# A change to a kernel

A Trainium2 kernel in Tile for eight cores. Each change is traced through the code before it is run; then its result is given, and at the end why.

## The reference

~~~python
import numpy as np
import jax
import jax.numpy as jnp
def _softmax(x, axis=-1):
    return jax.nn.softmax(x, axis=axis)
def _gelu(x):
    return jax.nn.gelu(x, approximate=True)
def _silu(x):
    return jax.nn.silu(x)
def _sigmoid(x):
    return jax.nn.sigmoid(x)
def _layernorm(x, axis=-1, eps=1e-05):
    m = jnp.mean(x, axis=axis, keepdims=True)
    v = jnp.var(x, axis=axis, keepdims=True)
    return (x - m) / jnp.sqrt(v + eps)
def _scatter_add(tgt, idx, src, axis=0):
    return tgt.at[idx].add(src)
def _segment_sum(src, seg, n):
    return jax.ops.segment_sum(src, seg, n)
kernel_name = 'mk_cond_resid_d2_seqx_r8_57bb48'
def setup_float32(seed: int=0):
    np.random.seed(seed)
    _w = jnp.asarray
    def _rec_inputs():
        import jax
        import jax.numpy as jnp
        _rk = jax.random.key(0)
        x = -0.0002071 + 1 * jax.random.normal(jax.random.fold_in(_rk, 1), (128, 32, 128), jnp.float32)
        _lenS = 32 - jax.random.randint(jax.random.fold_in(_rk, 7), (128,), 0, max(1, 32 // 4) + 1, jnp.int32)
        _lenS2 = 32 - jax.random.randint(jax.random.fold_in(_rk, 8), (128,), 0, max(1, 32 // 4) + 1, jnp.int32)
        cond_8 = jax.random.uniform(jax.random.fold_in(_rk, 11), (128, 8), jnp.float32, 0.0, 0.983423)
        return (x, cond_8)
    x, cond_8 = _rec_inputs()
    def _L0_cond_setup():
        import jax, jax.numpy as jnp
        import numpy as np
        R = 16
        ALPHA = 32.0
        SCALING = ALPHA / R
        key = jax.random.key(0)
        ks = jax.random.split(key, 6)
        B, T, C, O, E = (16, 1500, 128, 128, 8)
        x = jax.random.normal(ks[0], (B, T, C), dtype=jnp.float32)
        w = jax.random.uniform(ks[1], (B, E), dtype=jnp.float32)
        W_base = jax.random.normal(ks[2], (O, C), dtype=jnp.float32) * 0.02
        b_base = jax.random.normal(ks[3], (O,), dtype=jnp.float32) * 0.02
        As = jax.random.normal(ks[4], (E, R, C), dtype=jnp.float32) * 0.02
        Bs = jax.random.normal(ks[5], (E, O, R), dtype=jnp.float32) * 0.02
        return {'x': x, 'w': w, 'W_base': W_base, 'b_base': b_base, 'As': As, 'Bs': Bs}
    _L0_cond_all = _L0_cond_setup()
    _L0_cond_in = {k: v for k, v in _L0_cond_all.items() if k in ('W_base', 'b_base', 'As', 'Bs')}
    del _L0_cond_all
    def _L1_cond_setup():
        import jax, jax.numpy as jnp
        import numpy as np
        TOP_K = 2
        NUM_MOE_LAYERS = 12
        def _gemma_mlp(x, gate_w, up_w, down_w):
            g = jnp.einsum('bsh,hi->bsi', x, gate_w)
            u = jnp.einsum('bsh,hi->bsi', x, up_w)
            return jnp.einsum('bsi,ih->bsh', jax.nn.gelu(g, approximate=True) * u, down_w)
        key = jax.random.key(0)
        ks = jax.random.split(key, 8)
        B, S, H, I, E = (32, 32, 128, 512, 8)
        std = 0.02
        return {'x': jax.random.normal(ks[0], (B, S, H), jnp.float32), 'router_logits': jax.random.normal(ks[1], (B, E), jnp.float32), 'skill_gate': jax.random.normal(ks[2], (E, H, I), jnp.float32) * std, 'skill_up': jax.random.normal(ks[3], (E, H, I), jnp.float32) * std, 'skill_down': jax.random.normal(ks[4], (E, I, H), jnp.float32) * std, 'shared_gate': jax.random.normal(ks[5], (H, I), jnp.float32) * std, 'shared_up': jax.random.normal(ks[6], (H, I), jnp.float32) * std, 'shared_down': jax.random.normal(ks[7], (I, H), jnp.float32) * std}
    _L1_cond_all = _L1_cond_setup()
    _L1_cond_in = {k: v for k, v in _L1_cond_all.items() if k in ('skill_gate', 'skill_up', 'skill_down', 'shared_gate', 'shared_up', 'shared_down')}
    del _L1_cond_all
    return {'x': x, 'cond_8': cond_8, 'L0_cond_W_base': _L0_cond_in['W_base'], 'L0_cond_b_base': _L0_cond_in['b_base'], 'L0_cond_As': _L0_cond_in['As'], 'L0_cond_Bs': _L0_cond_in['Bs'], 'L1_cond_skill_gate': _L1_cond_in['skill_gate'], 'L1_cond_skill_up': _L1_cond_in['skill_up'], 'L1_cond_skill_down': _L1_cond_in['skill_down'], 'L1_cond_shared_gate': _L1_cond_in['shared_gate'], 'L1_cond_shared_up': _L1_cond_in['shared_up'], 'L1_cond_shared_down': _L1_cond_in['shared_down']}
def reference_float32(x, cond_8, L0_cond_W_base, L0_cond_b_base, L0_cond_As, L0_cond_Bs, L1_cond_skill_gate, L1_cond_skill_up, L1_cond_skill_down, L1_cond_shared_gate, L1_cond_shared_up, L1_cond_shared_down):
    import jax
    import jax.numpy as jnp
    def _L0_cond_ref(x, w, W_base, b_base, As, Bs):
        import jax, jax.numpy as jnp
        import numpy as np
        R = 16
        ALPHA = 32.0
        SCALING = ALPHA / R
        out = jnp.einsum('btc,oc->bto', x, W_base) + b_base
        h = jnp.einsum('btc,erc->bter', x, As)
        lora = jnp.einsum('bter,eor,be->bto', h, Bs, w)
        return out + lora * SCALING
    def _L1_cond_ref(x, router_logits, skill_gate, skill_up, skill_down, shared_gate, shared_up, shared_down):
        import jax, jax.numpy as jnp
        import numpy as np
        TOP_K = 2
        NUM_MOE_LAYERS = 12
        def _gemma_mlp(x, gate_w, up_w, down_w):
            g = jnp.einsum('bsh,hi->bsi', x, gate_w)
            u = jnp.einsum('bsh,hi->bsi', x, up_w)
            return jnp.einsum('bsi,ih->bsh', jax.nn.gelu(g, approximate=True) * u, down_w)
        B = x.shape[0]
        E = skill_gate.shape[0]
        rw = jax.nn.softmax(router_logits.astype(jnp.float32), axis=-1)
        w, sel = jax.lax.top_k(rw, TOP_K)
        w = w / w.sum(axis=-1, keepdims=True)
        w = w.astype(x.dtype)
        scale = 1.0 / NUM_MOE_LAYERS
        w = scale * w + (1.0 - scale) * jax.lax.stop_gradient(w)
        dense_w = jnp.zeros((B, E), x.dtype).at[jnp.arange(B)[:, None], sel].add(w)
        def step(acc, params):
            g, u, d, we = params
            return (acc + we[:, None, None] * _gemma_mlp(x, g, u, d), None)
        out, _ = jax.lax.scan(step, jnp.zeros_like(x), (skill_gate, skill_up, skill_down, dense_w.T))
        out = out + _gemma_mlp(x, shared_gate, shared_up, shared_down)
        return out
    x = x + _L0_cond_ref(x, cond_8, L0_cond_W_base, L0_cond_b_base, L0_cond_As, L0_cond_Bs)
    x = x + _L1_cond_ref(x, cond_8, L1_cond_skill_gate, L1_cond_skill_up, L1_cond_skill_down, L1_cond_shared_gate, L1_cond_shared_up, L1_cond_shared_down)
    return x
_drawn_inputs = setup_float32
def setup_float32(seed=0):
    import zlib
    import numpy as np
    out = dict(_drawn_inputs(seed))
    spreads = {}
    factors = {'L0_cond_b_base': 2.833,
     'L1_cond_skill_gate': 6.463,
     'L1_cond_skill_up': 6.396,
     'L1_cond_skill_down': 6.392,
     'L1_cond_shared_gate': 4.607,
     'L1_cond_shared_up': 4.525,
     'L1_cond_shared_down': 4.523}
    for name, (base, spread) in spreads.items():
        noise = np.random.default_rng([zlib.crc32(name.encode()), seed]).standard_normal(out[name].shape)
        drawn = base * np.exp(spread * noise) if base else spread * noise
        out[name] = jnp.asarray(drawn.astype(out[name].dtype))
    for name, factor in factors.items():
        out[name] = (out[name] * factor).astype(out[name].dtype)
    return out
def setup_inputs():
    return {k: jnp.asarray(v).astype(jnp.bfloat16) for k, v in setup_float32(0).items()}
def reference(**inputs):
    out = reference_float32(**{k: v.astype(jnp.float32) for k, v in inputs.items()})
    return jax.tree.map(lambda v: v.astype(jnp.bfloat16), out)
~~~

## The kernel

This version passes the check below.

~~~python
from contextlib import ExitStack
import ml_dtypes
import numpy as np
import concourse.bass as bass
import concourse.tile as tile
from concourse import mybir
from concourse.dve_ops import TENSOR_TENSOR_REDUCE
from concourse.libnrt import PhysicalAddress
from concourse.masks import make_identity
from concourse.replica_groups import get_dma_mask_from_physical, logical_to_physical_core_id
BF = mybir.dt.bfloat16
F32 = mybir.dt.float32
I32 = mybir.dt.int32
U32 = mybir.dt.uint32
U16 = mybir.dt.uint16
ACT = mybir.ActivationFunctionType
ALU = mybir.AluOpType
AX = mybir.AxisListType
ET = mybir.EngineType
R8 = ("core_b", "core_a", "hbm")
SLOT = [0, 1, 4, 5, 2, 3, 6, 7]
def input_shard_spec():
    return {"x": (R8, None, None), "cond_8": (R8, None)}
def _table():
    t = np.zeros((16, 321), np.float32)
    t[:, 177:193] = np.eye(16)
    for s in range(16):
        t[s, 0:128] = 16.0 * ((np.arange(128) % 16) == s)
        t[s, 128:144] = s < np.arange(16)
        t[s, 128 + s] = -100.0
        t[s, 144] = s
        t[s, 193:321] = (np.arange(128) // 8) == s
    t[:, 145:153] = np.arange(8)
    t[:, 153:161] = 16 * np.arange(8) + 100
    t[:, 161:177] = np.arange(16) - 100
    return t.astype(ml_dtypes.bfloat16)
def kernel(tc: tile.TileContext, ins: dict, outs: list) -> None:
    nc = tc.nc
    out = outs[0]
    x, cond = ins["x"], ins["cond_8"]
    table = nc.inline_tensor(_table(), name="route_table")
    with (
        tc.sbuf_pool(name="const", bufs=1) as cp,
        tc.sbuf_pool(name="wts", bufs=1) as wp,
        tc.sbuf_pool(name="act", bufs=1) as ap,
        tc.sbuf_pool(name="work", bufs=5) as kp,
        tc.psum_pool(name="pg", bufs=3) as pg,
        tc.psum_pool(name="pu", bufs=3) as pu,
        tc.psum_pool(name="py", bufs=2) as py,
        tc.manual_schedule(),
        ExitStack() as es,
    ):
        xtok = ap.tile([128, 4, 128], BF, name="xtok")
        nc.sync.dma_start(out=xtok[:].rearrange("p j f -> p (j f)"),
                          in_=x[:, :, :].rearrange("s t f -> (s t f)").rearrange("(p f) -> p f", p=128))
        as_ = cp.tile([128, 128], BF, name="as_")
        nc.sync.dma_start(out=as_[:], in_=ins["L0_cond_As"][:, :, :].rearrange("e r c -> (e r) c"))
        cond16 = cp.tile([16, 8], BF, name="cond16")
        nc.scalar.dma_start(out=cond16[:], in_=cond[:, :])
        bs = cp.tile([128, 8, 16], BF, name="bs")
        nc.scalar.dma_start(out=bs[:], in_=ins["L0_cond_Bs"][:, :, :].rearrange("e o r -> o e r"))
        nc.scalar.preload_act_table(ACT.Gelu_apprx_tanh)
        ct = cp.tile([16, 321], BF, name="ct")
        nc.gpsimd.dma_start(out=ct[:], in_=table[:, :])
        wb = cp.tile([128, 128], BF, name="wb")
        nc.gpsimd.dma_start(out=wb[:], in_=ins["L0_cond_W_base"][:, :])
        bb = cp.tile([128, 1], BF, name="bb")
        nc.gpsimd.dma_start(out=bb[:], in_=ins["L0_cond_b_base"][:].rearrange("(p o) -> p o", o=1))
        ident = cp.tile([128, 128], BF, name="ident")
        make_identity(nc, ident[:])
        sg = wp.tile([128, 512], BF, name="sg")
        su = wp.tile([128, 512], BF, name="su")
        sd = wp.tile([128, 4, 128], BF, name="sd")
        WG = [wp.tile([128, 2, 512], BF, name=f"wg{j}") for j in range(4)]
        WU = [wp.tile([128, 2, 512], BF, name=f"wu{j}") for j in range(4)]
        WD = [wp.tile([128, 2, 4, 128], BF, name=f"wd{j}") for j in range(4)]
        def ldg(t, n, j):
            nc.sync.dma_start(out=t[j][:], in_=ins[n][2 * j:2 * j + 2].rearrange("e h i -> h e i"))
        def ldd(j):
            (nc.gpsimd if j == 3 else nc.sync).dma_start(out=WD[j][:].rearrange("p e c h -> p e (c h)"),
                              in_=ins["L1_cond_skill_down"][2 * j:2 * j + 2].rearrange("e (p c) h -> p e (c h)", c=4))
        nc.sync.dma_start(out=sg[:], in_=ins["L1_cond_shared_gate"][:, :])
        ldg(WG, "L1_cond_skill_gate", 0)
        nc.sync.dma_start(out=su[:], in_=ins["L1_cond_shared_up"][:, :])
        ldg(WU, "L1_cond_skill_up", 0)
        ldd(0)
        for j in range(1, 4):
            ldg(WG, "L1_cond_skill_gate", j)
            ldg(WU, "L1_cond_skill_up", j)
            if j < 3:
                ldd(j)
        zz = cp.tile([128, 512], BF, name="zz")
        nc.vector.memset(zz[:], 0.0)
        oneb = cp.tile([16, 128], BF, name="oneb")
        nc.vector.memset(oneb[:], 1.0)
        ci = [cp.tile([128, 2], U16, name=f"ci{b}") for b in range(4)]
        for t in ci[2:]:
            nc.vector.memset(t[:], 0)
        xbuf = ap.tile([128, 1024 + 512 + 1024], BF, name="xbuf")
        nc.gpsimd.memset(xbuf[:, 0:1024].bitcast(F32), 0.0)
        nc.gpsimd.memset(xbuf[:, 1536:2560].bitcast(F32), 0.0)
        nc.gpsimd.dma_start(out=sd[:], in_=ins["L1_cond_shared_down"][:, :].rearrange("(p c) h -> p c h", c=4))
        x1T = xbuf[:, 1024:1536]
        ypad0 = ap.tile([128, 1056], BF, name="ypad0")
        yr = [ap.tile([128, m * 32], BF, name=f"y{b}") for b, m in enumerate((65, 34, 17, 17))]
        ypad1 = ap.tile([128, 1056], BF, name="ypad1")
        nc.vector.memset(ypad0[:].bitcast(F32), 0.0)
        nc.vector.memset(yr[0][:].bitcast(F32), 0.0)
        PIECES = [(1, 1, 0), (4, 2, 0), (2, 2, 0), (6, 2, 0), (1, 1, 1), (4, 2, 1), (2, 2, 1), (6, 2, 1)]
        got = [ap.tile([128, m, 256], BF, name=f"got{s0}{h}") for s0, m, h in PIECES]
        wm = pu.tile([128, 512], F32, name="wm", tag="u")
        def warm(n, w=512):
            for i in range(n):
                nc.tensor.matmul(wm[:, 0:w], lhsT=zz[:, 0:128], rhs=zz[:, 0:w], start=True, stop=True)
        warm(5)
        regs = {}
        for en, vs in ((nc.tensor, (1,)), (nc.scalar, (1,)), (nc.vector, (1,))):
            regs[en.engine] = {v: en.to_reg(v) for v in vs}
        cf = cp.tile([16, 8], F32, name="cf")
        nc.vector.tensor_copy(cf[:], cond16[:])
        crep = cp.tile([16, 8, 16], BF, name="crep")
        nc.vector.tensor_copy(crep[:], cond16[:].unsqueeze(2).to_broadcast([16, 8, 16]))
        m8 = cp.tile([16, 8], F32, name="m8")
        nc.vector.max(out=m8[:], in_=cf[:])
        ix = cp.tile([16, 8], U32, name="ix")
        nc.vector.max_index(out=ix[:], in_max=m8[:], in_values=cf[:])
        tps = [pg.tile([128, 2, 128], BF, name=f"tp{i}", tag="g") for i in range(2)]
        tqa = pg.tile([128, 128], BF, name="tqa", tag="g")
        pr = py.tile([128, 512], F32, name="pr", tag="y")
        main = [py.tile([128, 2, 128], F32, name="main0", tag="y")]
        l0w = [cp.tile([128, 128], BF, name=f"l0w{i}") for i in range(3)]
        xTt = [ap.tile([128, 2, 128], BF, name=f"xT{i}") for i in range(2)]
        xTh = [t[:].rearrange("p j t -> p (j t)") for t in xTt]
        for j in range(2):
            nc.tensor.transpose(tps[0][:, j, :], xtok[:, j, :], ident[:])
        nc.tensor.transpose(tqa[:], as_[:], ident[:])
        for j in range(2):
            nc.tensor.transpose(tps[1][:, j, :], xtok[:, 2 + j, :], ident[:])
        nc.tensor.matmul(pr[:, 16:32], lhsT=crep[:].rearrange("s e r -> s (e r)"), rhs=ident[0:16, 0:16], start=True, stop=True)
        def l0_x(j):
            nc.tensor.matmul(main[0][:, j, :], lhsT=xtok[:, j, :], rhs=ident[:], start=(j == 0), stop=False, skip_group_check=True)
        l0_x(0)
        nc.vector.tensor_copy(xTt[0][:], tps[0][:])
        nc.scalar.copy(l0w[0][:], tqa[:])
        nc.scalar.copy(xTt[1][:], tps[1][:])
        w2 = cp.tile([128, 16], F32, name="w2")
        nc.vector.tensor_scalar_mul(w2[:], pr[:, 16:32], 2.0)
        ixr = cp.tile([16, 2], F32, name="ixr")
        nc.vector.tensor_copy(ixr[:], ix[:, 0:2])
        ixf = cp.tile([16, 2], F32, name="ixf")
        nc.vector.tensor_tensor(out=ixf[:, 0:1], in0=ixr[:, 0:1], in1=ixr[:, 1:2], op=ALU.min)
        nc.vector.tensor_tensor(out=ixf[:, 1:2], in0=ixr[:, 0:1], in1=ixr[:, 1:2], op=ALU.max)
        tqw = pu.tile([128, 128], BF, name="tqw", tag="u")
        ph = [pu.tile([128, 512], F32, name=f"ph{i}", tag="u") for i in range(2)]
        tqb = pg.tile([128, 128], BF, name="tqb", tag="g")
        main.append(pg.tile([128, 2, 128], F32, name="main1", tag="g"))
        for i in range(2):
            nc.tensor.matmul(ph[i][:, 0:256], lhsT=l0w[0][:], rhs=xTh[i], start=True, stop=True)
            if i == 0:
                nc.tensor.transpose(tqw[:], wb[:], ident[:])
                nc.scalar.copy(l0w[1][:], tqw[:])
        l0_x(1)
        nc.tensor.transpose(tqb[:], bs[:].rearrange("o e r -> o (e r)"), ident[:])
        nc.scalar.copy(l0w[2][:], tqb[:])
        hts = [ap.tile([128, 2, 16, 8], BF, name=f"hts{i}") for i in range(2)]
        def lora(i):
            nc.vector.tensor_tensor(out=hts[i][:], in0=ph[i][:, 0:256].rearrange("p (j s t) -> p j s t", j=2, t=8),
                                    in1=w2[:].unsqueeze(1).unsqueeze(3).to_broadcast([128, 2, 16, 8]), op=ALU.mult)
        lora(0)
        lt = cp.tile([16, 2], F32, name="lt")
        mk = cp.tile([16, 2, 8], BF, name="mk")
        nc.vector.tensor_tensor(out=mk[:], in0=ct[:, 145:153].unsqueeze(1).to_broadcast([16, 2, 8]),
                                in1=ixf[:].unsqueeze(2).to_broadcast([16, 2, 8]), op=ALU.is_equal)
        lora(1)
        nc.vector.tensor_tensor(out=lt[:, 0:1], in0=ixr[:, 0:1], in1=ixr[:, 1:2], op=ALU.is_lt)
        mm = cp.tile([16, 8], BF, name="mm")
        nc.gpsimd.tensor_add(mm[:], mk[:, 0, :], mk[:, 1, :])
        d01 = cp.tile([16, 2], F32, name="d01")
        nc.gpsimd.tensor_sub(d01[:, 0:1], m8[:, 0:1], m8[:, 1:2])
        nc.gpsimd.tensor_sub(d01[:, 1:2], m8[:, 1:2], m8[:, 0:1])
        nc.gpsimd.tensor_scalar(out=lt[:, 1:2], in0=lt[:, 0:1], scalar1=2.0, scalar2=-1.0, op0=ALU.mult, op1=ALU.add)
        dd = cp.tile([16, 2], F32, name="dd")
        nc.gpsimd.tensor_scalar(out=dd[:], in0=d01[:], scalar1=lt[:, 1:2], scalar2=None, op0=ALU.mult)
        for i in range(2):
            nc.tensor.matmul(main[i][:].rearrange("p j t -> p (j t)"), lhsT=l0w[1][:], rhs=xTh[i], start=(i == 1), stop=False, skip_group_check=True)
        bbf = cp.tile([128, 1], F32, name="bbf")
        nc.scalar.copy(bbf[:], bb[:])
        x1h = x1T.rearrange("p (t h j) -> p h j t", h=2, j=2)
        def l0_end(i):
            nc.tensor.matmul(main[i][:].rearrange("p j t -> p (j t)"), lhsT=l0w[2][:], rhs=hts[i][:].rearrange("p j s t -> p (j s t)"),
                             start=False, stop=True, skip_group_check=True)
        l0_end(0)
        nc.scalar.activation(out=x1h[:, 0], in_=main[0][:], func=ACT.Identity, bias=bbf[:], scale=1.0)
        th = cp.tile([16, 2], F32, name="th")
        nc.scalar.activation(out=th[:], in_=dd[:], func=ACT.Tanh, scale=0.5)
        wk = cp.tile([16, 3], BF, name="wk")
        nc.gpsimd.tensor_scalar(out=wk[:, 0:2], in0=th[:], scalar1=0.5, scalar2=0.5, op0=ALU.mult, op1=ALU.add)
        w6 = cp.tile([16, 2], F32, name="w6")
        nc.gpsimd.tensor_tensor(out=w6[:], in0=wk[:, 0:2], in1=mk[:, :, 6], op=ALU.mult)
        nc.gpsimd.tensor_add(wk[:, 2:3], w6[:, 0:1], w6[:, 1:2])
        l0_end(1)
        nc.vector.scalar_tensor_tensor(out=x1h[:, 1], in0=main[1][:], scalar=bbf[:], in1=xTt[1][:], op0=ALU.add, op1=ALU.add)
        nc.tensor.matmul(pr[0:16, 0:8], lhsT=ct[:, 128:144], rhs=mm[:], start=True, stop=True)
        nc.tensor.matmul(pr[:, 8:16], lhsT=oneb[:], rhs=mm[:], start=True, stop=True)
        oo = cp.tile([16, 8, 16], BF, name="oo")
        nc.vector.tensor_tensor(out=oo[:], in0=pr[0:16, 0:8].unsqueeze(2).to_broadcast([16, 8, 16]),
                                in1=ct[:, 161:177].unsqueeze(1).to_broadcast([16, 8, 16]), op=ALU.is_equal)
        cnt = cp.tile([1, 8], I32, name="cnt")
        nc.vector.tensor_scalar(out=cnt[:], in0=pr[0:1, 8:16], scalar1=1.0, scalar2=32.0, op0=ALU.max, op1=ALU.mult)
        sr = cp.tile([16, 8], F32, name="sr")
        nc.vector.tensor_add(sr[:], pr[0:16, 0:8], ct[:, 153:161])
        pd = cp.tile([16, 2, 8], F32, name="pd")
        nc.gpsimd.tensor_tensor(out=pd[:], in0=mk[:], in1=sr[:].unsqueeze(1).to_broadcast([16, 2, 8]), op=ALU.mult)
        s6 = cp.tile([16, 1], BF, name="s6")
        nc.gpsimd.tensor_tensor(out=s6[:], in0=mm[:, 6:7], in1=sr[:, 6:7], op=ALU.mult)
        pi = py.tile([128, 256], F32, name="pi", tag="y")
        xl = cp.tile([16, 8], BF, name="xl")
        xi = cp.tile([128, 8], U16, name="xi")
        sl = cp.tile([128, 3], I32, name="sl")
        wt = cp.tile([128, 3], F32, name="wt")
        xs = [ap.tile([128, 2, 16, 32], BF, name=f"xs{j}") for j in range(4)]
        def xgather(j):
            nc.gpsimd.indirect_copy(xs[j][:].rearrange("p e s t -> p (e s t)").bitcast(F32).rearrange("p (n t) -> p n t", t=16),
                                    x1T.bitcast(F32).rearrange("p (s t) -> p s t", t=16), xi[:, 2 * j:2 * j + 2], i_know_this_is_slow=True)
        def lists_x():
            nc.tensor.matmul(pi[:, 0:8], lhsT=ct[:, 0:128], rhs=xl[:], start=True, stop=True)
            nc.tensor.matmul(pi[:, 64:66], lhsT=ct[:, 0:128], rhs=sid[:], start=True, stop=True)
            nc.tensor.matmul(pi[:, 66:67], lhsT=ct[:, 0:128], rhs=s6[:], start=True, stop=True)
            nc.tensor.matmul(pi[:, 32:35], lhsT=ct[:, 193:321], rhs=wk[:], start=True, stop=True)
            nc.vector.tensor_copy(xi[:], pi[:, 0:8])
            nc.vector.tensor_copy(sl[:], pi[:, 64:67])
            for j in range(4):
                xgather(j)
        def lists_clamp():
            nc.gpsimd.tensor_scalar(out=ci[0][:], in0=sl[:, 0:2], scalar1=1024, scalar2=None, op0=ALU.min)
            cm = cp.tile([128, 2], I32, name="cm")
            nc.gpsimd.tensor_scalar(out=cm[:], in0=sl[:, 0:2], scalar1=-1008, scalar2=0, op0=ALU.add, op1=ALU.max)
            nc.gpsimd.tensor_scalar(out=ci[1][:], in0=cm[:], scalar1=528, scalar2=None, op0=ALU.min)
            for b, o in ((2, -1520), (3, -1776)):
                nc.gpsimd.tensor_scalar(out=ci[b][:, 0:1], in0=sl[:, 4 - b:5 - b], scalar1=o, scalar2=0, op0=ALU.add, op1=ALU.max)
        def loads(eng_type):
            _, vals = nc.values_load_multi_w_load_instructions(
                cnt[0:1, 0:8], engines=[eng_type], min_val=1, max_val=512,
                skip_runtime_bounds_check_because="counts are clamped to 1..16 where they are computed")
            return vals
        shp = {}
        def shapes(en):
            one = (regs[en.engine][1],) * 2
            vals = loads(en.engine)
            shp[en.engine] = []
            for e in range(0, 8, 4):
                sr_ = [en.shape_register(e + i) for i in range(4)]
                en.move_shape(sr_, [[(one[0], vals[e + i]), one, one, one] for i in range(4)])
                shp[en.engine].extend(sr_)
        hs = ap.tile([128, 4, 512], BF, name="hs")
        x1v = x1T.rearrange("p (t h j) -> p h j t", h=2, j=2)
        hsv = hs[:].rearrange("p c (t h j) -> p c h j t", h=2, j=2)
        base = {}
        def base_mm(c):
            if c < 0:
                base[0] = py.tile([128, 2, 2, 128], F32, name="base", tag="y")
            for h in range(2):
                for j in range(2):
                    nc.tensor.matmul(base[0][:, h, j, :], lhsT=x1v[:, h, j] if c < 0 else hsv[:, c, h, j], rhs=ident[:] if c < 0 else sd[:, c, :],
                                     start=(c < 0 and h == 0 and j == 0), stop=(c == 3), skip_group_check=True)
        units = [("s", c) for c in range(4)] + [(e, c) for e in range(8) for c in range(4)]
        n = len(units)
        G, U, GE, HH, Y = {}, {}, {}, {}, {}
        def dyn(t, e, en):
            return t.shape_from_register(shp[en.engine][e])
        x1H, hs0 = (t.rearrange("p (t h j) -> p h t j", h=2, j=2) for t in (x1T, hs[:, 0, :]))
        def th2(t):
            return t[:, 0:256].rearrange("p (t j) -> p t j", j=2)
        def mm_gu(i, P, pool, tag, W, ws):
            if i >= n:
                return
            e, c = units[max(i, 0)]
            P[i] = pool.tile([128, 512], F32, name=tag + "_e", tag=tag)
            if i < 1:
                nc.tensor.matmul(th2(P[i]), lhsT=ws[:, bass.ds(0, 128, step=4)], rhs=x1H[:, i + 1], start=True, stop=True)
            elif e == "s":
                nc.tensor.matmul(P[i][:], lhsT=ws[:, bass.ds(c, 128, step=4)], rhs=x1T, start=True, stop=True)
            else:
                nc.tensor.matmul(dyn(P[i][:], e, nc.tensor), lhsT=W[e // 2][:, e % 2, bass.ds(c, 128, step=4)],
                                 rhs=dyn(xs[e // 2][:, e % 2].rearrange("p s t -> p (s t)"), e, nc.tensor), start=True, stop=True)
        def mm_g(i):
            mm_gu(i, G, pg, "g", WG, sg)
        def mm_u(i):
            mm_gu(i, U, pu, "u", WU, su)
        def gelu(i):
            e, c = units[max(i, 0)]
            GE[i] = kp.tile([128, 512], BF, name="ge_e", tag="ge")
            o, v = GE[i][:], G[i][:]
            if i < 1:
                o, v = o[:, 0:256], v[:, 0:256]
            elif e != "s":
                o, v = dyn(o, e, nc.scalar), dyn(v, e, nc.scalar)
            nc.scalar.activation(out=o, in_=v, func=ACT.Gelu_apprx_tanh)
        def mul(i):
            e, c = units[max(i, 0)]
            if i < 1:
                nc.vector.tensor_tensor(out=hs0[:, i + 1], in0=th2(GE[i]), in1=th2(U[i]), op=ALU.mult)
                return
            if e == "s":
                nc.vector.tensor_tensor(out=hs[:, c, :], in0=GE[i][:], in1=U[i][:], op=ALU.mult)
                return
            HH[i] = kp.tile([128, 512], BF, name="hh", tag="hh")
            nc.vector.custom_op(TENSOR_TENSOR_REDUCE, out=dyn(HH[i][:], e, nc.vector), in0=dyn(U[i][:], e, nc.vector),
                                in1=dyn(GE[i][:], e, nc.vector), s0=0.0, s1=1.0)
        def mm_d(i):
            if i < 0 or units[i][0] == "s":
                return
            e, c = units[i]
            if c == 0:
                Y[e] = py.tile([128, 512], F32, name="yps", tag="y")
            nc.tensor.matmul(dyn(Y[e][:], e, nc.tensor), lhsT=WD[e // 2][:, e % 2, c, :], rhs=dyn(HH[i][:], e, nc.tensor), start=(c == 0), stop=(c == 3))
        def yev(e):
            t, o = (yr[0], 512 * e) if e < 4 else (yr[1], 32 + 512 * (e - 4)) if e < 6 else (yr[e - 4], 32)
            nc.scalar.activation(out=dyn(t[:, o:o + 512], e, nc.scalar), in_=dyn(Y[e][:], e, nc.scalar), func=ACT.Identity)
        yg = [ap.tile([128, m, 32], BF, name=f"yg{b}") for b, m in enumerate((32, 32, 17, 17))]
        def ygather(b):
            nc.gpsimd.indirect_copy(yg[b][:].rearrange("p n t -> p (n t)").bitcast(F32).rearrange("p (n t) -> p n t", t=16),
                                    yr[b][:].bitcast(F32).rearrange("p (s t) -> p s t", t=16), ci[b][:], i_know_this_is_slow=True)
        fin = {}
        def combine(b, k, h):
            v = yg[b][:, 0:32 if b < 2 else 16].rearrange("p (k s) (q h j) -> p k h j (s q)", s=16, h=2, j=2)
            if (k, h) not in fin:
                pool, tag = (pu, "u") if k == 1 or k + h == 3 else (pg, "g")
                fin[k, h] = pool.tile([128, 2, 128], F32, name=f"fin{k}{h}", tag=tag)
            for j in range(2):
                nc.tensor.matmul(fin[k, h][:, j, :], lhsT=v[:, k if b < 2 else 0, h, j], rhs=ident[:], start=(b in (0, 2) and j == 0),
                                 stop=(b == (1, 3, 2)[k]), skip_group_check=True)
        mm_g(-1)
        mm_u(-1)
        mm_g(0)
        for e in range(8):
            nc.tensor.matmul(pi[0:16, 16 + e:17 + e], lhsT=oo[:, e, :], rhs=ct[:, 144:145], start=True, stop=True)
        mm_g(1)
        mm_u(0)
        for i in (-1, 0):
            gelu(i)
        mul(-1)
        nc.vector.tensor_copy(xl[:], pi[0:16, 16:24])
        sid = cp.tile([16, 2], BF, name="sid")
        with nc.allow_low_precision(reason="slot ids are integers below 128: exact in bf16"):
            nc.vector.tensor_reduce(out=sid[:], in_=pd[:], axis=AX.X, op=ALU.add)
        mul(0)
        mm_g(2)
        lists_x()
        mm_u(1)
        mm_u(2)
        coll = es.enter_context(tc.collective(replica_groups=[list(range(8))], shared_outs=[t[:] for t in got], sems=8))
        for t in yr[1:] + [ypad1]:
            nc.gpsimd.memset(t[:].bitcast(F32), 0.0)
        lists_clamp()
        ldd(3)
        shapes(nc.tensor)
        bsb = ap.tile([128, 512], F32, name="bsb")
        for i in range(n):
            if i == 3:
                shapes(nc.vector)
            if i == 4:
                shapes(nc.scalar)
            if i:
                gelu(i)
                mul(i)
            if i == 1:
                mm_u(3)
                base_mm(0)
            mm_g(i + 3)
            if i > 1:
                mm_u(i + 2)
            mm_d(i - 1)
            if i >= 11 and i % 4 == 3:
                yev(i // 4 - 2)
            if i == 0:
                base_mm(-1)
            if i in (2, 3, 4):
                base_mm(i - 1)
            if i == 3:
                nc.scalar.copy(wt[:], pi[:, 32:35])
            if i in (7, 9):
                nc.scalar.copy(bsb[:, 128 * (i - 7):128 * (i - 5)], base[0][:, (i - 7) // 2].rearrange("p j f -> p (j f)"))
            if i in (23, 31):
                ygather(i // 31)
            if i >= n - 3:
                combine(*((0, 0, 0), (0, 1, 0), (1, 0, 0))[i - n + 3])
        mm_d(n - 1)
        ygather(2)
        yev(7)
        ygather(3)
        osb = ap.tile([128, 2, 256], BF, name="osb")
        tmp = [ap.tile([128, 256], F32, name=f"tmp{i}") for i in range(6)]
        for b, k, h in ((1, 1, 0), (0, 0, 1), (1, 0, 1), (2, 2, 0), (2, 2, 1), (0, 1, 1), (1, 1, 1), (3, 1, 0), (3, 1, 1)):
            combine(b, k, h)
        def axpy(o, k, h, prev):
            nc.vector.scalar_tensor_tensor(out=o, in0=fin[k, h][:].rearrange("p j f -> p (j f)"), scalar=wt[:, k:k + 1], in1=prev, op0=ALU.mult, op1=ALU.add)
        axpy(tmp[0][:], 0, 0, bsb[:, 0:256])
        axpy(tmp[1][:], 2, 0, tmp[0][:])
        axpy(osb[:, 0, :], 1, 0, tmp[1][:])
        for i, k in ((2, 0), (3, 2)):
            nc.scalar.activation(out=tmp[i][:], in_=fin[k, 1][:].rearrange("p j f -> p (j f)"), func=ACT.Identity, scale=wt[:, k:k + 1])
        nc.gpsimd.tensor_add(tmp[4][:], tmp[2][:], tmp[3][:])
        axpy(tmp[5][:], 1, 1, bsb[:, 256:512])
        nc.vector.tensor_add(osb[:, 1, :], tmp[5][:], tmp[4][:])
        ov = out[:, :, :].rearrange("b t f -> (b t f)").rearrange("(r p h f) -> h p r f", r=8, p=128, h=2)
        for arm in tc.SwitchCoreId([ET.Pool, ET.SP, ET.Activation]):
            rank = arm.logical % 8
            phys = [logical_to_physical_core_id(arm.logical - rank + r, arm.node_id_4) for r in range(8)]
            masks = [get_dma_mask_from_physical(phys[r], phys[0]) for r in range(8)]
            if rank:
                to = PhysicalAddress.from_phys(phys[0])
                for h in range(2):
                    k, s0 = next((k, s0) for k, (s0, m, ph_) in enumerate(PIECES) if ph_ == h and s0 <= SLOT[rank] < s0 + m)
                    coll.remote_dma(got[k][:, SLOT[rank] - s0, :], osb[:, h, :], remote_sem=coll.sems[k], pid=to.pnc, routing_id=to.rid, dma_engine_mask=masks[rank])
            else:
                nc.gpsimd.dma_start(out=ov[0][:, 0], in_=osb[:, 0, :])
                coll.wait_entry_barrier(synchronizes=[])
                for k, (s0, m, h) in enumerate(PIECES):
                    coll.wait_inc(coll.sems[k], sum(masks[r].bit_count() for r in range(1, 8) if s0 <= SLOT[r] < s0 + m), acquire=[got[k][:]])
                    if k == 1:
                        nc.gpsimd.dma_start(out=ov[1][:, 0], in_=osb[:, 1, :])
                    (nc.gpsimd if k == 4 else nc.sync).dma_start(out=ov[h][:, s0:s0 + m], in_=got[k][:])
        es.close()
~~~

## The check

Each version is built for the chip and then run in the instruction-level simulator with its race detector on. The run must end, and the outputs must be finite and agree with the reference within bounds. A version can fail by a data race, a semaphore race, a deadlock, NaN or inf, wrong values, a read of memory that it has not written, or a refusal by the build. The simulator fills memory that was never written with NaN and refuses most reads of bytes that still belong to an earlier tile. Tile gives a tile its slot at its first write; tiles of one tag take their slots in the order in which the code first writes them, while other ready work may be reordered; a deadlock over slots is found when the kernel is built.

## Change 1, to the kernel above

~~~diff
--- before.py
+++ after.py
@@ -350,10 +350,10 @@
         mm_u(1)
         mm_u(2)
         coll = es.enter_context(tc.collective(replica_groups=[list(range(8))], shared_outs=[t[:] for t in got], sems=8))
+        ldd(3)
         for t in yr[1:] + [ypad1]:
             nc.gpsimd.memset(t[:].bitcast(F32), 0.0)
         lists_clamp()
-        ldd(3)
         shapes(nc.tensor)
         bsb = ap.tile([128, 512], F32, name="bsb")
         for i in range(n):
@@ -371,8 +371,8 @@
             if i > 1:
                 mm_u(i + 2)
             mm_d(i - 1)
-            if i >= 11 and i % 4 == 3:
-                yev(i // 4 - 2)
+            if 11 <= i < 32 and i % 4 == 3 or i == 34:
+                yev((i + 1) // 4 - 3)
             if i == 0:
                 base_mm(-1)
             if i in (2, 3, 4):
~~~

### Trace

1. Hunk by hunk.
   - Hunk 1: `ldd(3)` moves from after `lists_clamp()` to directly after the `coll` line. It touches WD[3] and the GpSimd queue.
   - Hunk 2: the guard of `yev` becomes `11 <= i < 32 and i % 4 == 3 or i == 34`, and the argument becomes `(i + 1) // 4 - 3` instead of `i // 4 - 2`. It touches Y[e] (PSUM, tag "y", bufs=2) and yr[0..3].

2. Hunk 1: could WD[3] be read or overwritten wrongly? `ldd` picks `nc.gpsimd if j == 3`, and the tile `wd3` has its own name in a bufs=1 pool. Its only writer is this DMA. Its readers are `mm_d` with `WD[e // 2]` for e = 6, 7, first at i = 29. The memsets it now precedes write yr[1..3] and ypad1, and `lists_clamp` writes ci and cm; none overlaps WD[3]. Tile adds the DMA-to-matmul semaphore from the data dependence. The operands are unchanged, a plain SBUF load. It closes.

3. Hunk 2, original schedule. `units` has 4 + 32 = 36 entries, so n = 36. Unit index of (e, c) is 4 + 4e + c, and `mm_d(i - 1)` runs it at i = 5 + 4e + c. Y[e] is therefore complete at i = 8 + 4e: Y[0] at 8, Y[5] at 28, Y[6] at 32, Y[7] after the loop by `mm_d(n - 1)`. The old rule fired at i = 11, 15, ..., 35 with e = 0, ..., 6, and `yev(7)` follows the loop.

4. New schedule by hand. The guard parses as (A and B) or C.
   - i = 11: 12 // 4 - 3 = 0.
   - i = 15: 16 // 4 - 3 = 1.
   - i = 19, 23, 27: 2, 3, 4.
   - i = 31: 32 // 4 - 3 = 5.
   - i = 34: 35 // 4 = 8, and 8 - 3 = 5.
   - i = 35: 35 < 32 is false, so no call.
   The calls are 0, 1, 2, 3, 4, 5, 5, and then 7. Expert 5 is evacuated twice and expert 6 never.

5. Does the repeated `yev(5)` break slots or hang? Y[7] is first written by `mm_d(32)` at i = 33, while Y[5] is still to be read at i = 34. Y[6] has no reader, so its last access is `mm_d(31)` at i = 32 and its slot comes free after that. If Y[7] takes that slot, nothing waits on ACT. If instead Y[7] must have Y[5]'s slot, PE waits for the second `yev(5)`. On ACT that read stands behind `gelu(33)` and `gelu(34)`, whose G tiles come from `mm_g(33)` at i = 30 and `mm_g(34)` at i = 31, both earlier on PE than `mm_d(32)`. The ge buffers need `mul(28)` and `mul(29)`, also fed by earlier matmuls. No cycle forms under either allocation.

6. Does the second `yev(5)` race? It reads Y[5], whose release depends on all accessors, so the data is still there. It writes yr[1] at 32 + 512 = 544, up to 1056 of 1088 columns, in range. `ygather(1)` at i = 31 reads yr[1] earlier in program order; the write-after-read is tracked by Tile. The values written equal those already there. No fault arises here. The Trainium skill's PSUM page forbids two engines on one bank and quadrant at once; Y[5] and a live Y[7] are separate tiles, hence separate banks.

7. What does yr[2] hold? For e = 6, `yev` would choose `yr[e - 4]` = yr[2] at offset 32. Its only other writer is the loop `for t in yr[1:] + [ypad1]`, a memset to 0.0. So the bytes are initialised: no NaN and no unwritten read. `ygather(2)` runs without complaint and copies zeros into yg[2] for every index in ci[2].

8. Does anything restore expert 6? Its output reaches the result through `combine(2, 2, 0)` and `combine(2, 2, 1)`, which fill fin[2, h], weighted by `wt[:, 2]` in `axpy(tmp[1][:], 2, 0, tmp[0][:])` and in the ACT pass for k = 2. The index clamp for b = 2 subtracts 1520, mapping only expert 6's slots past the zero slot; yr[0] and yr[1] hold experts 0..5. No other path carries expert 6, so its weighted term is zero.

9. Is the loss visible? Each sequence selects two of eight experts from random `cond_8`, over 128 sequences, so many choose expert 6. The weights are scaled by about 6.4, giving standard deviations near 0.13; with 128 and 512 long contractions the expert output is larger than the residual itself. Removing it far exceeds bf16 tolerance.

10. Forecast: the build and run end, with no race or hang found. The certain fault, on every schedule, is that `(34 + 1) // 4 - 3` is 5, so yr[2] stays zero and every token routed to expert 6 loses that expert's term. The outputs are finite and wrong.

Verdict before the run: it gives wrong values (chance of passing: 2 in 100).

### Result

The version gave wrong values.

~~~text
AssertionError: relative error 3.047429e-01 > 2e-2
assert 0.304742870958835 < 0.02
~~~

## Trying a fix

Step 4 found this fault: at i = 34 the argument `(i + 1) // 4 - 3` is 5, so `yev(6)` is missing. The relative error 3.047429e-01 against 2e-2 is expert 6's lost term. The repair must supply 6 at i = 34 and keep the earlier calls.

~~~diff
--- before.py
+++ after.py
@@ -373,5 +373,5 @@
             mm_d(i - 1)
             if 11 <= i < 32 and i % 4 == 3 or i == 34:
-                yev((i + 1) // 4 - 3)
+                yev((i + 2) // 4 - 3)
             if i == 0:
                 base_mm(-1)
~~~

The argument gives 0 to 5 at i = 11, 15, 19, 23, 27 and 31, and 36 // 4 - 3 = 6 at i = 34; `yev(7)` follows the loop. Y[6] is complete at i = 32. Y[7], first written at i = 33, can take the slot that `yev(5)` frees at i = 31, so the two slots suffice. yr[2] is filled before `ygather(2)`. The moved `ldd(3)` touches only WD[3]; a hidden second fault is unlikely. Chance of passing: 96 in 100.

The patched version passed the check.

The run confirms that 6 at i = 34 restores the output to within the check's bounds, on the simulator only, as the patched version was not run on a chip. The patch cures the fault, adds no ordering and gives up no part of the change: `ldd(3)` stays early and expert 6 is evacuated one trip sooner. The two hunks passed together; neither was tested alone. The code shows no other place to mend.

## Why change 1 failed

The case is decided by the code's own arithmetic: the index passed to `yev` must name each of experts 0 to 6 over the trips that fire, after its Y tile is complete and before the gather that reads its result. Before the change, the guard admitted only i = 11, 15, ..., 35, where `i // 4 - 2` rises by exactly one, and `yev(7)` closed the list. A chip would execute the same wrong calls and lose the same term (not run).

The trace in hindsight. Step 4 decided it, by evaluating the index at every firing; steps 7 and 8 carried the missing expert to the output through the zeroed `yr[2]`. Step 5 left open which slot Y[7] takes; the run of the failing version reached the value comparison, so no hang arose, though the slot itself is not shown. Step 9's size was an estimate; the result confirms only that the loss is far beyond the bound. The repeated `yev(5)` of step 6 is gone from the patched version.

To carry over. When a loop's firing condition and its derived index change together, evaluate the index at every trip that fires, the special-case trip above all, and check that no expert is left out and that each is evacuated after its tile is complete and before its result is read. A repeated evacuation of an intact tile, as in step 6, is not itself the fault; the expert that it displaces is.
